# A change to a kernel

A Trainium2 kernel in Tile for eight cores. Each change is traced through the code before it is run; then its result is given, and at the end why.

## The inputs

From the reference program:

~~~python
kernel_name = 'mk_vit_tower_postln_d1_tok_img1024_r4_1adfb1'
~~~

The reference program's inputs, by name, type and shape, before any split over the cores:

~~~text
x: bfloat16 [64, 3, 96, 96]
L0_tok_ln1_g: bfloat16 [768]
L0_tok_ln1_b: bfloat16 [768]
L0_tok_W_proj: bfloat16 [768, 256]
L0_tok_b_proj: bfloat16 [256]
L0_tok_ln2_g: bfloat16 [256]
L0_tok_ln2_b: bfloat16 [256]
L0_tok_cls_token: bfloat16 [1, 1, 256]
L0_tok_pos_emb: bfloat16 [1, 37, 256]
L0_attn_Wq: bfloat16 [256, 256]
L0_attn_bq: bfloat16 [256]
L0_attn_Wk: bfloat16 [256, 256]
L0_attn_bk: bfloat16 [256]
L0_attn_Wv: bfloat16 [256, 256]
L0_attn_bv: bfloat16 [256]
L0_attn_Wo: bfloat16 [256, 256]
L0_attn_bo: bfloat16 [256]
L0_ffn_W_qkv: bfloat16 [256, 768]
L0_ffn_b_qkv: bfloat16 [768]
L0_ffn_W_gate: bfloat16 [256, 8]
L0_ffn_b_gate: bfloat16 [8]
L0_ffn_W_experts: bfloat16 [8, 256, 256]
L0_ffn_b_experts: bfloat16 [8, 256]
~~~

## The kernel

This version passes the check below. Lines that stand in the diff are not repeated here, as marked.

~~~python
import numpy as np
import ml_dtypes
import concourse.bass as bass
import concourse.tile as tile
from concourse import mybir
BF = mybir.dt.bfloat16
F32 = mybir.dt.float32
ALU = mybir.AluOpType
# ... lines 9 to 14 stand in the diff
    c = np.zeros((128, 128 + 5 * 74), np.float32)
    c[:, :128] = np.eye(128)
    for u, base in enumerate((0, 64)):
        for j in range(37):
            c[base + j, 128 + (2 * u) * 74 + j] = 1.0
            c[base + j, 128 + (2 * u + 1) * 74 + 37 + j] = 1.0
    for j in range(74):
        c[j % 37, 128 + 4 * 74 + j] = 1.0
        c[37 + (j % 37 == 0), 128 + 4 * 74 + j] = 1.0
    return c.astype(ml_dtypes.bfloat16)
def kernel(tc, ins, outs):
    nc = tc.nc
    out = outs[0]
    V, S, P, T, Y = nc.vector, nc.scalar, nc.gpsimd, nc.tensor, nc.sync
    cst_d = nc.inline_tensor(_consts(), "cst_tab")
    from contextlib import ExitStack
    es = ExitStack()
    with es:
        W = es.enter_context(tc.sbuf_pool(name="wts", bufs=1))
        wk = es.enter_context(tc.sbuf_pool(name="work", bufs=2))
# ... lines 35 to 44 stand in the diff
        b1 = W.tile([128, 6], BF, name="b1")
        cst = W.tile([128, 128 + 370], BF, name="cst")
        x = ins["x"]
        ones = W.tile([128, 128], BF, name="ones")
        V.memset(ones[:], 1.0)
        warm = W.tile([128, 512], BF, name="warm")
        V.memset(warm[:], 0.0)
        wb = bank(1)
        for _ in range(NWARM):
            T.matmul(wb[:], ones[:], warm[:], start=True, stop=True)
        GB = W.tile([128, 6, 96], BF, name="GB")
        V.memset(GB[:], 0.0)
        xv = x[:, :, :, :].rearrange("(q b) c (h ph) w -> q (b c h) (ph w)", q=2, ph=16)
        Y.dma_start(out=X3[:, 0, :], in_=xv[0])
        S.dma_start(out=cst[:], in_=cst_d[:, :])
        S.dma_start(out=Wr[:].rearrange("p f c e -> p f (c e)"),
                    in_=ins["L0_tok_W_proj"][:, :].rearrange("(f p c) e -> p f (c e)", f=2, c=3))
        S.preload_act_table_set("natural_log_exp_and_others")
        Y.dma_start(out=g1[:].rearrange("p (f c) -> p f c", f=2),
                    in_=ins["L0_tok_ln1_g"][:].rearrange("(f p c) -> p f c", f=2, c=3), allow_slow_non_contiguous=True)
        Y.dma_start(out=X3[:, 1, :], in_=xv[1])
        Y.dma_start(out=b1[:].rearrange("p (f c) -> p f c", f=2),
                    in_=ins["L0_tok_ln1_b"][:].rearrange("(f p c) -> p f c", f=2, c=3), allow_slow_non_contiguous=True)
        ident = cst[:, 0:128]
        sel = [cst[:, 128 + 74 * i:128 + 74 * (i + 1)] for i in range(4)]
        araw = []
        for n in ("Wq", "Wk", "Wv", "Wo"):
            t = W.tile([128, 2, 256], BF, name="raw" + n)
            Y.dma_start(out=t[:], in_=ins["L0_attn_" + n][:, :].rearrange("(o p) i -> p o i", p=128))
            araw.append(t)
        ROWS = W.tile([128, 4, 256], BF, name="ROWS")
        V.memset(ROWS[:], 0.0)
        bprow, bqrow, bq2row, borow = [ROWS[:, i, :] for i in range(4)]
        bgrow = W.tile([128, 8], BF, name="bgrow")
        V.memset(bgrow[:], 0.0)
        BE = W.tile([128, 256], BF, name="BE")
        V.memset(BE[:], 0.0)
        GPr = W.tile([39, 512], BF, name="GPr")
        V.memset(GPr[:], 0.0)
        P.dma_start(out=bprow[0:1], in_=ins["L0_tok_b_proj"][:].unsqueeze(0))
        P.dma_start(out=GPr[37:38, 0:256], in_=ins["L0_tok_ln2_g"][:].unsqueeze(0))
        P.dma_start(out=GPr[0:37, 256:512], in_=ins["L0_tok_pos_emb"][0])
        P.dma_start(out=GPr[37:38, 256:512], in_=ins["L0_tok_ln2_b"][:].unsqueeze(0))
        P.dma_start(out=GPr[38:39, 256:512], in_=ins["L0_tok_cls_token"][0])
        Y.dma_start(out=bqrow[0:1], in_=ins["L0_attn_bq"][:].unsqueeze(0))
        Y.dma_start(out=borow[0:1], in_=ins["L0_attn_bo"][:].unsqueeze(0))
        bvc = W.tile([128, 2], BF, name="bvc")
        Y.dma_start(out=bvc[:], in_=ins["L0_attn_bv"][:].rearrange("(o p) -> p o", p=128), allow_slow_non_contiguous=True)
        Wf = W.tile([128, 2, 768], BF, name="Wf")
        Y.dma_start(out=Wf[:], in_=ins["L0_ffn_W_qkv"][:, :].rearrange("(o p) i -> p o i", p=128))
        Y.dma_start(out=bq2row[0:1], in_=ins["L0_ffn_b_qkv"][0:256].unsqueeze(0))
        Wg = W.tile([128, 2, 8], BF, name="Wg")
        Y.dma_start(out=Wg[:], in_=ins["L0_ffn_W_gate"][:, :].rearrange("(o p) i -> p o i", p=128), allow_slow_non_contiguous=True)
        Y.dma_start(out=bgrow[0:1], in_=ins["L0_ffn_b_gate"][:].unsqueeze(0))
        Y.dma_start(out=BE[0:8, :], in_=ins["L0_ffn_b_experts"][:, :])
        Y.dma_start(out=BE[8:9, :], in_=ins["L0_ffn_b_qkv"][512:768].unsqueeze(0))
        We = W.tile([128, 8, 2, 256], BF, name="We")
        for e in range(0, 8, 2):
            Y.dma_start(out=We[:, e:e + 2].rearrange("p e o f -> p (e o) f"),
                        in_=ins["L0_ffn_W_experts"][e:e + 2].rearrange("e (o p) f -> p (e o) f", p=128))
        XT = [W.tile([128, 6, 2, 74], BF, name=f"XT{q}") for q in range(2)]
        for q in range(2):
            V.memset(XT[q][:, :, :, 0:74:37], 0.0)
        eps5 = W.tile([128, 1], F32, name="eps5")
        V.memset(eps5[:], 1e-5)
        R = W.tile([96, 4, 74], BF, name="R")
        P.memset(R[64:96], 1.0)
        e32 = W.tile([96, 96], BF, name="e32")
        P.memset(e32[:], 0.0)
        P.memset(e32[0:1, 32:33], 1.0)
        e32c = W.tile([96, 1], BF, name="e32c")
        P.memset(e32c[:], 0.0)
        P.memset(e32c[32:33, :], 1.0)
        g1f = W.tile([128, 6], F32, name="g1f")
        P.tensor_copy(g1f[:], g1[:])
        P.tensor_scalar(GB[:, :, 0:1], g1[:].unsqueeze(2), -1.0, None, op0=ALU.mult)
        P.tensor_copy(GB[:, :, 32:33], b1[:].unsqueeze(2))
        WqM = W.tile([128, 2, 4, 128], BF, name="WqM")
        P.memset(WqM[:], 0.0)
        def mask_cols(dst, par):
            return dst.rearrange("p (f two) (g r) -> p f two g r", two=2, r=32)[:, :, par, :, par * 16:par * 16 + 16]
        def head_cols(src, par):
            return src.rearrange("p (f g r) -> p f g r", f=2, r=32)[:, :, :, par * 16:par * 16 + 16]
        Wr6 = Wr[:].rearrange("p f c e -> p (f c) e")
        vps, epsvs = [None, None], [None, None]
        Wp = W.tile([128, 6, 256], BF, name="Wp")
        CB = W.tile([96, 256], BF, name="CB")
        Xw = [W.tile([72, 6, 256], BF, name=f"Xw{q}") for q in range(2)]
        SQ = [W.tile([128, 6, 148], BF, name=f"sq{q}") for q in range(2)]
        XF = [t[:].rearrange("p j u t -> p j (u t)") for t in XT]
        def x_windows(q):
            V.tensor_copy(Xw[q][:].rearrange("p w (a r) -> p w a r", a=16), X3[:, q, :].rearrange("p (a w r) -> p w a r", a=16, w=6))
        def x_transpose(q):
            tiles = []
            for f in range(2):
                t = bank(q)
                tb = t[:, 0:216].bitcast(BF)
                for w in range(6):
                    T.transpose(tb[:, w * 72:(w + 1) * 72], Xw[q][:, w, f * 128:(f + 1) * 128], ident[0:72, 0:72])
                tiles.append(tb)
            return tiles
        def x_evac(q, tiles):
            for f in range(2):
                src_ = tiles[f].rearrange("p (w b c h) -> p c b h w", w=6, b=4, c=3)
                dst_ = XT[q][:, 3 * f:3 * f + 3].rearrange("p c u (b t) -> p c (u b) t", b=2)[:, :, :, 1:37].rearrange("p c b (h w) -> p c b h w", w=6)
                (V.tensor_copy, S.copy)[f](dst_, src_)
            xa, sa = XF[q], SQ[q]
            V.tensor_tensor(sa[:, 0:3], xa[:, 0:3], xa[:, 0:3], op=ALU.mult)
            S.square(sa[:, 3:6], xa[:, 3:6])
        def x_sums(q):
            sp = bank(q)
            for k in range(2):
                for j in range(6):
                    T.matmul(sp[0:64, k * 148:(k + 1) * 148], ones[:, 0:64], (XF[q], SQ[q])[k][:, j, :],
                             start=(j == 0), stop=(j == 5))
            return sp
        def x_stats(q, sp):
            Rq = R[:, 2 * q:2 * q + 2, :].rearrange("p a b -> p (a b)")
            m2 = wk.tile([64, 148], F32, name="m2")
            S.activation(m2[:], sp[0:64, 0:148], ACT.Square, scale=1.0 / 768)
            V.tensor_scalar(Rq[0:32], sp[0:32, 0:148], 1.0 / 768, None, op0=ALU.mult)
            var = wk.tile([64, 148], F32, name="var")
            V.scalar_tensor_tensor(var[:], sp[0:64, 148:296], 1.0 / 768, m2[:], op0=ALU.mult, op1=ALU.subtract)
            lnv = wk.tile([64, 148], F32, name="lnv")
            S.activation(lnv[32:64], var[32:64], ACT.Ln, bias=eps5[32:64])
            S.activation(Rq[32:64], lnv[32:64], ACT.Exp, scale=0.5)
        def x_proj(q):
            vps[q] = vp = bank(q)
            for pr in range(2):
                for j in range(6):
                    T.matmul(vp[0:74, pr * 256:(pr + 1) * 256], XT[q][:, j, pr, :], Wp[:, j, :], start=(j == 0 and pr == 0), stop=False)
        def x_bias(q):
            vp = vps[q]
            for pr in range(2):
                T.matmul(vp[0:74, pr * 256:(pr + 1) * 256], R[:, 2 * q + pr, :], CB[:], start=False, stop=(pr == 1))
            stp = bank(q)
            for u in range(2):
                T.matmul(stp[0:74, u:u + 1], R[:, 2 * q + u, :], e32c[:], start=True, stop=True)
# ... lines 183 to 225 stand in the diff
            P.memset(t[:], 0.0)
            for par in range(2):
                P.tensor_copy(mask_cols(t[:], par), head_cols(src, par))
            BQ.append(t)
        Wq2M = W.tile([128, 2, 4, 128], BF, name="Wq2M")
        P.memset(Wq2M[:], 0.0)
# ... lines 232 to 267 stand in the diff
            for u in range(2):
# ... lines 269 to 287 stand in the diff
                self.li, self.xT, self.wq, self.wk, self.wv, self.bq = li, xT, wq, wk_, wv, bq
                self.V = W.tile([128, 4, 16, 17], BF, name=f"V{li}")
                P.memset(self.V[:, :, :, 16:17], 1.0)
                self.Pt = []
                for q in range(2):
# ... lines 293 to 443 stand in the diff
            eq = every[:, q].rearrange("p r a e -> p r (a e)")
            with tc.collective(replica_groups=[list(range(8))], shared_outs=[eq], sems=1) as cc:
                (recv,) = cc.sems
                inc = cc.remote_dma_broadcast_einops(eq, fin[:, 2 * q:2 * q + 2].rearrange("p a e -> p (a e)"),
                                                     remote_sem=recv, repeat="R p f -> S p R f")
# ... lines 449 to 454 stand in the diff
~~~

## The check

Each version is built for the chip and then run in the instruction-level simulator with its race detector on. The run must end, and the outputs must be finite and agree with the reference within bounds. A version can fail by a data race, a semaphore race, a deadlock, NaN or inf, wrong values, a read of memory that it has not written, or a refusal by the build. The simulator fills memory that was never written with NaN and refuses most reads of bytes that still belong to an earlier tile. Tile gives a tile its slot at its first write; tiles of one tag take their slots in the order in which the code first writes them, while other ready work may be reordered; a deadlock over slots is found when the kernel is built.

## Change 1, to the kernel above

~~~diff
--- before.py
+++ after.py
@@ -9,6 +9,7 @@
 ACT = mybir.ActivationFunctionType
 AX = mybir.AxisListType
 NWARM = 6
+LAG = 3.0
 def input_shard_spec():
     return {"x": (("core_a", "core_b", "hbm"), None, None, None)}
 def _consts():
@@ -35,10 +36,6 @@
         ps = es.enter_context(tc.psum_pool(name="ps", bufs=4))
         def bank(q):
             return ps.tile([128, 512], F32, name=f"ps{q}", tag=f"ps{q}", bufs=4)
-        def fill(q, dep, n):
-            b = bank(q)
-            for _ in range(n):
-                T.matmul(b[:, 0:dep.free_size()], ones[:], dep, start=True, stop=True)
         X3 = W.tile([72, 2, 1536], BF, name="X3")
         Wr = W.tile([128, 2, 3, 256], BF, name="Wr")
         g1 = W.tile([128, 6], BF, name="g1")
@@ -183,43 +180,14 @@
             epsv = wk.tile([74, 2], F32, name="epsv")
             S.activation(epsv[:], stp[0:74, 0:2], ACT.Square, scale=float(np.sqrt(1e-5)))
             epsvs[q] = epsv
-        ET = mybir.EngineType
-        with tc.manual_schedule(engines={ET.PE, ET.DVE, ET.Activation}):
-            x_windows(0)
-            t0 = x_transpose(0)
-            x_windows(1)
-            x_evac(0, t0)
-            t1 = x_transpose(1)
-            sp0 = x_sums(0)
-            x_evac(1, t1)
-            cb = bank(1)
-            T.matmul(cb[0:96, 0:256], e32[:], bprow[0:96], start=True, stop=False)
-            for j in range(6):
-                V.tensor_scalar(Wp[:, j, :], Wr6[:, j, :], g1f[:, j:j + 1], None, op0=ALU.mult)
-                T.matmul(cb[0:96, 0:256], GB[:, j, :], Wr6[:, j, :], start=False, stop=(j == 5))
-            x_stats(0, sp0)
-            S.copy(CB[:], cb[0:96, 0:256])
-            x_proj(0)
-            x_bias(0)
-            sp1 = x_sums(1)
-            x_stats(1, sp1)
-            x_proj(1)
-            x_bias(1)
         WkT = W.tile([128, 2, 256], BF, name="WkT")
         WvT = W.tile([128, 2, 256], BF, name="WvT")
         WoT = W.tile([128, 2, 256], BF, name="WoT")
-        for wi in range(4):
-            pt = bank(wi % 2)
-            ptb = pt[:, 0:256].bitcast(BF).rearrange("p (i o) -> p i o", i=2)
-            for it in range(2):
-                for o in range(2):
-                    T.transpose(ptb[:, it, o * 128:(o + 1) * 128], araw[wi][:, o, it * 128:(it + 1) * 128], ident)
-            if wi == 0:
-                for it in range(2):
-                    for par in range(2):
-                        S.copy(mask_cols(WqM[:, it], par), head_cols(ptb[:, it], par))
-            else:
-                S.copy([None, WkT, WvT, WoT][wi][:], ptb)
+        GP = W.tile([74, 512], BF, name="GP")
+        G2, PB = GP[:, 0:256], GP[:, 256:512]
+        boB = W.tile([74, 256], BF, name="boB")
+        bvb = W.tile([128, 2, 74], BF, name="bvb")
+        P.tensor_copy(bvb[:], bvc[:].unsqueeze(2).broadcast_to([128, 2, 74]))
         BQ = []
         for li, src in enumerate((bqrow, bq2row)):
             t = W.tile([128, 4, 128], BF, name=f"BQ{li}")
@@ -232,36 +200,56 @@
         for it in range(2):
             for par in range(2):
                 P.tensor_copy(mask_cols(Wq2M[:, it], par), head_cols(Wf[:, it, 0:256], par))
-        gp = bank(1)
-        T.matmul(gp[0:74, :], cst[0:39, 424:498], GPr[:], start=True, stop=True)
-        GP = W.tile([74, 512], BF, name="GP")
-        S.copy(GP[:], gp[0:74, :])
-        G2, PB = GP[:, 0:256], GP[:, 256:512]
-        pb = bank(0)
-        bvb = W.tile([128, 2, 74], BF, name="bvb")
-        P.tensor_copy(bvb[:], bvc[:].unsqueeze(2).broadcast_to([128, 2, 74]))
-        for it in range(2):
-            T.matmul(pb[0:74, 0:256], bvb[:, it, :], WoT[:, it, :], start=(it == 0), stop=False)
-        T.matmul(pb[0:74, 0:256], ones[:, 0:74], borow[:], start=False, stop=True)
-        boB = W.tile([74, 256], BF, name="boB")
-        S.copy(boB[:], pb[0:74, 0:256])
-        def ln(dst, src, eps):
-            st = wk.tile([74, 2, 6], F32, name="st", bufs=4)
-            mv = wk.tile([74, 2, 2], F32, name="mv", bufs=4)
-            for u in range(2):
-                V.bn_stats(st[:, u], src[:, u])
-            for u in range(2):
-                V.bn_aggr(mv[:, u], st[:, u])
-            l = wk.tile([74, 2], F32, name="l", bufs=4)
-            rs = wk.tile([74, 2], F32, name="rs", bufs=4)
-            if eps is None:
-                S.activation(l[:], mv[:, :, 1], ACT.Ln, bias=eps5[0:74])
+        ones2 = W.tile([128, 148], BF, name="ones2")
+        P.memset(ones2[:], 1.0)
+        def prep_w(wi, q):
+            pt = bank(q)
+            ptb = pt[:, 0:256].bitcast(BF).rearrange("p (i o) -> p i o", i=2)
+            for it in range(2):
+                for o in range(2):
+                    T.transpose(ptb[:, it, o * 128:(o + 1) * 128], araw[wi][:, o, it * 128:(it + 1) * 128], ident)
+            if wi == 0:
+                for it in range(2):
+                    for par in range(2):
+                        S.copy(mask_cols(WqM[:, it], par), head_cols(ptb[:, it], par))
             else:
-                V.tensor_tensor(l[:], mv[:, :, 1], eps, op=ALU.add)
-                S.activation(l[:], l[:], ACT.Ln)
-            S.activation(rs[:], l[:], ACT.Exp, scale=-0.5)
-            for u in range(2):
-                V.tensor_scalar(dst[:, u], src[:, u], mv[:, u, 0:1], rs[:, u:u + 1], op0=ALU.subtract, op1=ALU.mult)
+                S.copy([None, WkT, WvT, WoT][wi][:], ptb)
+        def prep_gp(q):
+            gp = bank(q)
+            T.matmul(gp[0:74, :], cst[0:39, 424:498], GPr[:], start=True, stop=True)
+            S.copy(GP[:], gp[0:74, :])
+        def prep_bo(q):
+            pb = bank(q)
+            for it in range(2):
+                T.matmul(pb[0:74, 0:256], bvb[:, it, :], WoT[:, it, :], start=(it == 0), stop=False)
+            T.matmul(pb[0:74, 0:256], ones[:, 0:74], borow[:], start=False, stop=True)
+            S.copy(boB[:], pb[0:74, 0:256])
+        class LN:
+            def __init__(self, dst, src, eps):
+                self.dst, self.src, self.eps = dst, src, eps
+            def stats(self):
+                st = wk.tile([74, 2, 6], F32, name="st", bufs=4)
+                self.mv = wk.tile([74, 2, 2], F32, name="mv", bufs=4)
+                for u in range(2):
+                    V.bn_stats(st[:, u], self.src[:, u])
+                for u in range(2):
+                    V.bn_aggr(self.mv[:, u], st[:, u])
+            def rstd(self):
+                mv = self.mv
+                l = wk.tile([74, 2], F32, name="l", bufs=4)
+                self.rs = rs = wk.tile([74, 2], F32, name="rs", bufs=4)
+                if self.eps is None:
+                    S.activation(l[:], mv[:, :, 1], ACT.Ln, bias=eps5[0:74])
+                else:
+                    V.tensor_tensor(l[:], mv[:, :, 1], self.eps, op=ALU.add)
+                    S.activation(l[:], l[:], ACT.Ln)
+                S.activation(rs[:], l[:], ACT.Exp, scale=-0.5)
+            def apply(self):
+                rs, mv = self.rs, self.mv
+                nm = wk.tile([74, 1], F32, name="nmr", bufs=4)
+                V.scalar_tensor_tensor(nm[:], mv[:, 1, 0:1], -1.0, rs[:, 1:2], op0=ALU.mult, op1=ALU.mult)
+                V.tensor_scalar(self.dst[:, 0], self.src[:, 0], mv[:, 0, 0:1], rs[:, 0:1], op0=ALU.subtract, op1=ALU.mult)
+                S.activation(self.dst[:, 1], self.src[:, 1], ACT.Identity, scale=rs[:, 1:2], bias=nm[:])
         def transpose_to(dst, src, q):
             t = bank(q)
             tb = t[:, 0:148].bitcast(BF).rearrange("p (u f q) -> p u f q", u=2, f=2)
@@ -269,19 +257,15 @@
                 for ft in range(2):
                     T.transpose(tb[:, u, ft, :], src[:, u, ft * 128:(ft + 1) * 128], ident[0:74, 0:74])
             S.copy(dst, tb)
-        def rows(t, u):
-            return t[0:74, u * 256:(u + 1) * 256]
+        def pairs(t):
+            return t[0:74].rearrange("p (u e) -> p u e", u=2)
         h_tm = W.tile([74, 4, 256], BF, name="h_tm")
         hres = W.tile([74, 4, 256], BF, name="hres")
         hT = W.tile([128, 4, 2, 74], BF, name="hT")
-        for q in range(2):
-            zn = wk.tile([74, 2, 256], BF, name="zn")
-            ln(zn[:], vps[q][0:74].rearrange("p (u e) -> p u e", u=2), epsvs[q][:])
-            hq = h_tm[:, 2 * q:2 * q + 2, :]
-            V.tensor_tensor(zn[:], zn[:], G2.unsqueeze(1).broadcast_to([74, 2, 256]), op=ALU.mult)
-            V.tensor_tensor(hq, zn[:], PB.unsqueeze(1).broadcast_to([74, 2, 256]), op=ALU.add)
-            P.tensor_tensor(hres[:, 2 * q:2 * q + 2, :], hq, boB[:].unsqueeze(1).broadcast_to([74, 2, 256]), op=ALU.add)
-            transpose_to(hT[:, 2 * q:2 * q + 2], hq, q)
+        h2 = W.tile([74, 4, 256], BF, name="h2")
+        h2T = W.tile([128, 4, 2, 74], BF, name="h2T")
+        fin = W.tile([74, 4, 256], BF, name="fin")
+        RZ = [W.tile([128, 2, 2, 16], F32, name=f"RZ{q}") for q in range(2)]
         PAD = 32
         class Attn:
             def __init__(self, li, xT, wq, wk_, wv, bq):
@@ -293,151 +277,203 @@
                     t = W.tile([128, 1184 + PAD], BF, name=f"Pt{li}{q}")
                     P.memset(t[:, 1184:], 1.0)
                     self.Pt.append(t)
+                self.QK = [W.tile([128, 6, 2, 74], BF, name=f"QK{li}{q}") for q in range(2)]
                 self.A = [[W.tile([128, 256], BF, name=f"A{li}{q}{a}") for a in range(2)] for q in range(2)]
-            def scores(self, q):
-                QK = W.tile([128, 6, 2, 74], BF, name=f"QK{self.li}{q}")
+                self.sb = [None, None]
+            def qk(self, q, half):
                 xq = self.xT[:, 2 * q:2 * q + 2]
-                for half in range(2):
-                    qk = bank(q)
-                    for k, s in enumerate(((0, 1, 4), (2, 3, 5))[half]):
-                        o_ = qk[:, k * 148:(k + 1) * 148].rearrange("p (u c) -> p u c", u=2)
-                        if s < 4:
-                            T.matmul(qk[:, k * 148:(k + 1) * 148], self.bq[:, s, :], ones2[:], start=True, stop=False)
-                        for it in range(2):
-                            w_ = self.wq[:, it, s, :] if s < 4 else self.wk[:, it, (s - 4) * 128:(s - 3) * 128]
-                            T.matmul(o_, w_, xq[:, :, it, :], start=(it == 0 and s >= 4), stop=(it == 1))
-                    (V.tensor_copy if half == 0 else S.copy)(
-                        QK[:, 3 * half:3 * half + 3].rearrange("p s u c -> p (s u c)"), qk[:, 0:444])
-                vp_ = bank(q)
-                for u in range(2):
+                t = bank(q)
+                for k in range(3):
+                    o_ = t[:, k * 148:(k + 1) * 148].rearrange("p (u c) -> p u c", u=2)
+                    s = 2 * half + k
+                    if k < 2:
+                        T.matmul(t[:, k * 148:(k + 1) * 148], self.bq[:, s, :], ones2[:], start=True, stop=False)
                     for it in range(2):
-                        T.matmul(vp_[0:64, u * 256:(u + 1) * 256], xq[:, u, it, 0:64], self.wv[:, it, :], start=(it == 0), stop=(it == 1))
+                        w_ = self.wq[:, it, s, :] if k < 2 else self.wk[:, it, half * 128:(half + 1) * 128]
+                        T.matmul(o_, w_, xq[:, :, it, :], start=(it == 0 and k == 2), stop=(it == 1))
+                (S.copy, V.tensor_copy)[half](self.QK[q][:, 3 * half:3 * half + 3].rearrange("p s u c -> p (s u c)"), t[:, 0:444])
+            def v(self, q):
+                xq = self.xT[:, 2 * q:2 * q + 2]
+                t = bank(q)
+                for u in range(2):
                     for it in range(2):
-                        T.matmul(vp_[64:101, u * 256:(u + 1) * 256], xq[:, u, it, 37:74], self.wv[:, it, :], start=(it == 0), stop=(it == 1))
-                V.tensor_copy(self.V[0:101, 2 * q:2 * q + 2, :, 0:16], vp_[0:101].rearrange("p (u h d) -> p u h d", u=2, h=16))
+                        T.matmul(t[0:64, u * 256:(u + 1) * 256], xq[:, u, it, 0:64], self.wv[:, it, :], start=(it == 0), stop=(it == 1))
+                    for it in range(2):
+                        T.matmul(t[64:101, u * 256:(u + 1) * 256], xq[:, u, it, 37:74], self.wv[:, it, :], start=(it == 0), stop=(it == 1))
+                S.copy(self.V[0:101, 2 * q:2 * q + 2, :, 0:16], t[0:101].rearrange("p (u h d) -> p u h d", u=2, h=16))
+            def scores(self, q, ft, D=None):
+                if ft == 0:
+                    self.sb[q] = [bank(q) for _ in range(4)]
+                sb, QK, last = self.sb[q], self.QK[q], D is None
+                for i_ in (range(3), range(3, 4)):
+                    for u, i in [(u, i) for u in range(2) for i in i_]:
+                        r = slice(32 * i, 32 * i + 32)
+                        c = slice((u * 2 + ft) * 74, (u * 2 + ft) * 74 + 74)
+                        T.matmul(sb[i][0:64, c], QK[r, 3 * ft + 2, u, 0:64],
+                                 QK[r, 3 * ft:3 * ft + 2, u, 0:37], start=True, stop=last, tile_position=(32 * i, 0))
+                        if not last:
+                            T.matmul(sb[i][0:64, c], ones[0:37, 0:64], D[i][0:37, c], start=False, stop=True, tile_position=(0, 0))
+                        T.matmul(sb[i][64:101, c], QK[r, 3 * ft + 2, u, 37:74],
+                                 QK[r, 3 * ft:3 * ft + 2, u, 37:74], start=True, stop=last, tile_position=(32 * i, 64))
+                        if not last:
+                            T.matmul(sb[i][64:101, c], ones[64:101, 0:37], D[i][64:101, c], start=False, stop=True, tile_position=(64, 64))
+            def exps(self, q):
+                for i in range(4):
+                    S.activation(self.Pt[q][0:101, i * 296:(i + 1) * 296], self.sb[q][i][0:101, 0:296], ACT.Exp, scale=0.25)
+            def row_max(self, q):
+                QK, D = self.QK[q], []
                 sb = [bank(q) for _ in range(4)]
-                for ft in range(2):
-                    for u in range(2):
-                        for i in range(4):
-                            r = slice(32 * i, 32 * i + 32)
-                            c0 = (u * 2 + ft) * 74
-                            T.matmul(sb[i][0:64, c0:c0 + 74], QK[r, 3 * ft + 2, u, 0:64],
-                                     QK[r, 3 * ft:3 * ft + 2, u, 0:37], start=True, stop=True, tile_position=(32 * i, 0))
-                            T.matmul(sb[i][64:101, c0:c0 + 74], QK[r, 3 * ft + 2, u, 37:74],
-                                     QK[r, 3 * ft:3 * ft + 2, u, 37:74], start=True, stop=True, tile_position=(32 * i, 64))
+                idq = wk.tile([128, 37], BF, name="idq", bufs=1)
+                V.tensor_tensor(idq[:], ident[:, 0:37], ident[:, 64:101], op=ALU.add)
                 for i in range(4):
-                    S.activation(self.Pt[q][0:101, i * 296:(i + 1) * 296], sb[i][0:101, 0:296], ACT.Exp, scale=0.25)
+                    r = slice(32 * i, 32 * i + 32)
+                    for g in range(8):
+                        u, ft, par = g // 4, (g // 2) % 2, g % 2
+                        T.matmul(sb[i][0:64, g * 37:(g + 1) * 37], QK[r, 3 * ft + par, u, 0:64],
+                                 QK[r, 3 * ft + 2, u, 0:37], start=True, stop=True, tile_position=(32 * i, 0))
+                        T.matmul(sb[i][64:101, g * 37:(g + 1) * 37], QK[r, 3 * ft + par, u, 37:74],
+                                 QK[r, 3 * ft + 2, u, 37:74], start=True, stop=True, tile_position=(32 * i, 64))
+                    mx = wk.tile([128, 8], F32, name="mx")
+                    V.tensor_reduce(mx[0:101], sb[i][0:101, 0:296].rearrange("p (g k) -> p g k", g=8), axis=AX.X, op=ALU.max)
+                    V.tensor_scalar(mx[0:101], mx[0:101], -1.0, None, op0=ALU.mult)
+                    d = wk.tile([128, 296], BF, name=f"D{i}", bufs=1)
+                    V.tensor_tensor(d[0:101].rearrange("p (g k) -> p g k", g=8), mx[0:101].unsqueeze(2).broadcast_to([101, 8, 37]),
+                                    idq[0:101].unsqueeze(1).broadcast_to([101, 8, 37]), op=ALU.mult)
+                    D.append(d)
+                return D
             def pv(self, q):
                 Pt = self.Pt[q]
-                bk = [bank(q), bank(q)]
-                for h in range(16):
-                    for ab in range(2):
-                        kb = 64 * ab
-                        for u in range(2):
-                            M = 64 if u == 0 else 37
-                            ft, i, par = h // 8, (h % 8) // 2, h % 2
-                            off = i * 296 + (u * 2 + ft) * 74 + par * 37
-                            T.matmul(bk[ab][64 * u:64 * u + M, h * 17:h * 17 + 17], Pt[kb:kb + 37, off:off + M],
-                                     self.V[kb:kb + 37, 2 * q + u, h, :], start=True, stop=True, tile_position=(kb, 64 * u))
+                self.bk = bk = [bank(q), bank(q)]
+                for i in range(4):
+                    for ft in range(2):
+                        for par in range(2):
+                            h = 8 * ft + 2 * i + par
+                            for ab in range(2):
+                                for u in range(2):
+                                    kb, M = 64 * ab, (64, 37)[u]
+                                    off = i * 296 + (u * 2 + ft) * 74 + par * 37
+                                    T.matmul(bk[ab][64 * u:64 * u + M, h * 17:h * 17 + 17], Pt[kb:kb + 37, off:off + M],
+                                             self.V[kb:kb + 37, 2 * q + u, h, :], start=True, stop=True, tile_position=(kb, 64 * u))
+            def norm(self, q):
                 for ab in range(2):
-                    ov = bk[ab][:, 0:272].rearrange("p (h d) -> p h d", h=16)
-                    rz = wk.tile([128, 16], F32, name="rz", bufs=4)
-                    V.reciprocal(rz[0:101], ov[0:101, :, 16])
+                    ov = self.bk[ab][:, 0:272].rearrange("p (h d) -> p h d", h=16)
+                    rz = RZ[q][0:101, self.li, ab]
+                    V.reciprocal(rz, ov[0:101, :, 16])
                     V.tensor_tensor(self.A[q][ab][0:101, :].rearrange("p (h d) -> p h d", h=16), ov[0:101, :, 0:16],
-                                    rz[0:101].unsqueeze(2).broadcast_to([101, 16, 16]), op=ALU.mult)
-        ones2 = W.tile([128, 148], BF, name="ones2")
-        P.memset(ones2[:], 1.0)
+                                    rz.unsqueeze(2).broadcast_to([101, 16, 16]), op=ALU.mult)
         at1 = Attn(0, hT, WqM, WkT, WvT, BQ[0])
-        h2 = W.tile([74, 4, 256], BF, name="h2")
-        h2T = W.tile([128, 4, 2, 74], BF, name="h2T")
         at2 = Attn(1, h2T, Wq2M, Wf[:, :, 256:512], Wf[:, :, 512:768], BQ[1])
-        def proj(q):
-            A = at1.A[q]
-            t = bank(q)
-            tv = t[:, 0:296].rearrange("p (u f q) -> p u f q", u=2, f=2)
-            for u in range(2):
-                for ft in range(2):
-                    for ab in range(2):
-                        T.matmul(tv[:, u, ft, :], A[ab][0:101, ft * 128:(ft + 1) * 128], sel[2 * u + ab][0:101], start=(ab == 0), stop=(ab == 1))
-            aT = wk.tile([128, 2, 2, 74], BF, name="aT")
-            S.copy(aT[:], tv)
-            r_ = bank(q)
-            for u in range(2):
-                T.matmul(rows(r_, u), ident[0:74, 0:74], hres[:, 2 * q + u, :], start=True, stop=False)
-                for it in range(2):
-                    T.matmul(rows(r_, u), aT[:, u, it, :], WoT[:, it, :], start=False, stop=(it == 1))
-            h2q = h2[:, 2 * q:2 * q + 2, :]
-            ln(h2q, r_[0:74].rearrange("p (u e) -> p u e", u=2), None)
-            transpose_to(h2T[:, 2 * q:2 * q + 2], h2q, q)
-        def gate(q):
-            lg = bank(q)
-            m8 = wk.tile([74, 2, 8], F32, name="m8")
-            nm = wk.tile([74, 2], F32, name="nm")
-            ex = wk.tile([74, 2, 8], F32, name="ex")
-            sm = wk.tile([74, 2], F32, name="sm")
-            em = wk.tile([74, 2, 8], F32, name="em")
-            lv = lg[0:74, 0:16].rearrange("p (u e) -> p u e", u=2)
-            for u in range(2):
-                for it in range(2):
-                    T.matmul(lv[:, u], h2T[:, 2 * q + u, it, :], Wg[:, it, :], start=(it == 0), stop=False)
-                T.matmul(lv[:, u], ones[:, 0:74], bgrow[:], start=False, stop=True)
-            for u in range(2):
-                V.max(m8[:, u], lv[:, u])
-            V.tensor_scalar(nm[:], m8[:, :, 0], -1.0, None, op0=ALU.mult)
-            for u in range(2):
-                S.activation(ex[:, u], lv[:, u], ACT.Exp, bias=nm[:, u:u + 1], accum_out=sm[:, u:u + 1])
-            V.reciprocal(sm[:], sm[:])
-            for u in range(2):
-                V.scalar_tensor_tensor(em[:, u], lv[:, u], m8[:, u, 1:2], ex[:, u], op0=ALU.is_ge, op1=ALU.mult)
-            C = wk.tile([74, 2, 128], BF, name="C")
-            P.memset(C[:], 0.0)
-            P.memset(C[:, :, 8:9], 1.0)
-            for u in range(2):
-                V.tensor_scalar(C[:, u, 0:8], em[:, u], sm[:, u:u + 1], None, op0=ALU.mult)
-            xs = W.tile([128, 2, 8, 2, 74], BF, name=f"xs{q}")
-            Cb = W.tile([128, 2, 9, 74], BF, name=f"Cb{q}")
-            for u in range(2):
-                cbp = [bank(q), bank(q)]
+        Cs = [W.tile([74, 2, 128], BF, name=f"C{q}") for q in range(2)]
+        for q in range(2):
+            P.memset(Cs[q][:], 0.0)
+            P.memset(Cs[q][:, :, 8:9], 1.0)
+        class Stream:
+            def __init__(self, q):
+                self.q = q
+                self.sl = slice(2 * q, 2 * q + 2)
+                self.zn = W.tile([74, 2, 256], BF, name=f"zn{q}")
+                self.xs = W.tile([128, 2, 8, 2, 74], BF, name=f"xs{q}")
+                self.Cb = W.tile([128, 2, 9, 74], BF, name=f"Cb{q}")
+                self.flag = W.tile([1, 1], mybir.dt.int32, name=f"flag{q}")
+            def e_stats(self):
+                self.ln = LN(self.zn[:], pairs(vps[self.q]), epsvs[self.q][:])
+                self.ln.stats()
+            def ln_rstd(self):
+                self.ln.rstd()
+            def ln_apply(self):
+                self.ln.apply()
+            def e_h(self):
+                zn, hq = self.zn, h_tm[:, self.sl, :]
+                V.tensor_tensor(zn[:], zn[:], G2.unsqueeze(1).broadcast_to([74, 2, 256]), op=ALU.mult)
+                V.tensor_tensor(hq, zn[:], PB.unsqueeze(1).broadcast_to([74, 2, 256]), op=ALU.add)
+            def e_res(self):
+                hq = h_tm[:, self.sl, :]
+                P.tensor_tensor(hres[:, self.sl, :], hq, boB[:].unsqueeze(1).broadcast_to([74, 2, 256]), op=ALU.add)
+            def e_T(self):
+                transpose_to(hT[:, self.sl], h_tm[:, self.sl, :], self.q)
+            def sel_T(self):
+                q, A = self.q, at1.A[self.q]
+                t = bank(q)
+                tv = t[:, 0:296].rearrange("p (u f q) -> p u f q", u=2, f=2)
+                for u in range(2):
+                    for ft in range(2):
+                        for ab in range(2):
+                            T.matmul(tv[:, u, ft, :], A[ab][0:101, ft * 128:(ft + 1) * 128], sel[2 * u + ab][0:101], start=(ab == 0), stop=(ab == 1))
+                self.aT = wk.tile([128, 2, 2, 74], BF, name="aT")
+                S.copy(self.aT[:], tv)
+            def res(self):
+                self.r_ = bank(self.q)
+                for u in range(2):
+                    T.matmul(pairs(self.r_)[:, u], ident[0:74, 0:74], hres[:, 2 * self.q + u, :], start=(u == 0), stop=False)
+            def wo(self):
+                for u in range(2):
+                    for it in range(2):
+                        T.matmul(pairs(self.r_)[:, u], self.aT[:, u, it, :], WoT[:, it, :], start=False, stop=(u + it == 2))
+                self.ln = LN(h2[:, self.sl, :], pairs(self.r_), None)
+            def ln_stats(self):
+                self.ln.stats()
+            def h2_T(self):
+                transpose_to(h2T[:, self.sl], h2[:, self.sl, :], self.q)
+            def g_logits(self):
+                q = self.q
+                lg = bank(q)
+                self.lv = lg[0:74, 0:16].rearrange("p (u e) -> p u e", u=2)
+                for u in range(2):
+                    for it in range(2):
+                        T.matmul(self.lv[:, u], h2T[:, 2 * q + u, it, :], Wg[:, it, :], start=(it == 0), stop=False)
+                    T.matmul(self.lv[:, u], ones[:, 0:74], bgrow[:], start=False, stop=True)
+            def g_soft(self):
+                lv = self.lv
+                m8 = wk.tile([74, 2, 8], F32, name="m8")
+                nm = wk.tile([74, 2], F32, name="nm")
+                ex = wk.tile([74, 2, 8], F32, name="ex")
+                sm = wk.tile([74, 2], F32, name="sm")
+                em = wk.tile([74, 2, 8], F32, name="em")
+                for u in range(2):
+                    V.max(m8[:, u], lv[:, u])
+                V.tensor_scalar(nm[:], m8[:, :, 0], -1.0, None, op0=ALU.mult)
+                for u in range(2):
+                    S.activation(ex[:, u], lv[:, u], ACT.Exp, bias=nm[:, u:u + 1], accum_out=sm[:, u:u + 1])
+                self.m8, self.ex, self.sm, self.em = m8, ex, sm, em
+            def g_comb(self):
+                lv, m8, ex, sm, em = self.lv, self.m8, self.ex, self.sm, self.em
+                V.reciprocal(sm[:], sm[:])
+                for u in range(2):
+                    V.scalar_tensor_tensor(em[:, u], lv[:, u], m8[:, u, 1:2], ex[:, u], op0=ALU.is_ge, op1=ALU.mult)
+                for u in range(2):
+                    V.tensor_scalar(Cs[self.q][:, u, 0:8], em[:, u], sm[:, u:u + 1], None, op0=ALU.mult)
+            def g_bcast(self, u):
+                C = Cs[self.q]
+                cbp = [bank(self.q), bank(self.q)]
                 for e in range(9):
                     w_ = C[:, u, e:e + 1].broadcast_to([74, 128]) if e < 8 else C[:, u]
                     T.matmul(cbp[e // 5][:, (e % 5) * 74:(e % 5 + 1) * 74], w_, ident[0:74, 0:74], start=True, stop=True)
-                S.copy(Cb[:, u, 0:5], cbp[0][:, 0:370].rearrange("p (e c) -> p e c", e=5))
-                S.copy(Cb[:, u, 5:9], cbp[1][:, 0:296].rearrange("p (e c) -> p e c", e=4))
-                V.tensor_tensor(xs[:, u], Cb[:, u, 0:8].unsqueeze(2).broadcast_to([128, 8, 2, 74]),
-                                h2T[:, 2 * q + u].unsqueeze(1).broadcast_to([128, 8, 2, 74]), op=ALU.mult)
-            return Cb, xs
-        fin = W.tile([74, 4, 256], BF, name="fin")
-        def moe(q, Cb, xs):
-            xo = wk.tile([128, 2, 2, 74], BF, name="xo")
-            fm = [bank(q), bank(q)]
-            for ft in range(2):
+                S.copy(self.Cb[:, u, 0:5], cbp[0][:, 0:370].rearrange("p (e c) -> p e c", e=5))
+                S.copy(self.Cb[:, u, 5:9], cbp[1][:, 0:296].rearrange("p (e c) -> p e c", e=4))
+            def g_xs(self, u):
+                V.tensor_tensor(self.xs[:, u], self.Cb[:, u, 0:8].unsqueeze(2).broadcast_to([128, 8, 2, 74]),
+                                h2T[:, 2 * self.q + u].unsqueeze(1).broadcast_to([128, 8, 2, 74]), op=ALU.mult)
+            def moe(self, ft):
+                q = self.q
+                if ft == 0:
+                    self.xo = wk.tile([128, 2, 2, 74], BF, name="xo")
                 fs = slice(ft * 128, (ft + 1) * 128)
-                T.matmul(fm[ft][:, 0:148], BE[:, fs], Cb[:, :, 8, :], start=True, stop=False)
+                fm = bank(q)
+                T.matmul(fm[:, 0:148], BE[:, fs], self.Cb[:, :, 8, :], start=True, stop=False)
                 for e in range(8):
                     for it in range(2):
-                        T.matmul(fm[ft][:, 0:148], We[:, e, it, fs], xs[:, :, e, it, :], start=False, stop=False)
+                        T.matmul(fm[:, 0:148], We[:, e, it, fs], self.xs[:, :, e, it, :], start=False, stop=False)
                 for u in range(2):
                     for ab in range(2):
-                        T.matmul(fm[ft][:, u * 74:(u + 1) * 74], at2.A[q][ab][0:101, fs], sel[2 * u + ab][0:101], start=False, stop=(u + ab == 2))
-                V.tensor_tensor(xo[:, :, ft, :], fm[ft][:, 0:148].rearrange("p (u t) -> p u t", u=2), h2T[:, 2 * q:2 * q + 2, ft, :], op=ALU.add)
-            r_ = bank(q)
-            rb = r_[0:74, 0:256].bitcast(BF).rearrange("p (u e) -> p u e", u=2)
-            for u in range(2):
-                for ft in range(2):
-                    T.transpose(rb[:, u, ft * 128:(ft + 1) * 128], xo[:, u, ft, :], ident)
-            ln(fin[:, 2 * q:2 * q + 2], rb, None)
-        for q in range(2):
-            at1.scores(q)
-        for q in range(2):
-            at1.pv(q)
-        for q in range(2):
-            proj(q)
-        gx = []
-        for q in range(2):
-            at2.scores(q)
-            gx.append(gate(q))
-        for q in range(2):
-            at2.pv(q)
+                        T.matmul(fm[:, u * 74:(u + 1) * 74], at2.A[q][ab][0:101, fs], sel[2 * u + ab][0:101], start=False, stop=(u + ab == 2))
+                V.tensor_tensor(self.xo[:, :, ft, :], fm[:, 0:148].rearrange("p (u t) -> p u t", u=2), h2T[:, self.sl, ft, :], op=ALU.add)
+            def o_T(self):
+                r_ = bank(self.q)
+                rb = r_[0:74, 0:256].bitcast(BF).rearrange("p (u e) -> p u e", u=2)
+                for u in range(2):
+                    for ft in range(2):
+                        T.transpose(rb[:, u, ft * 128:(ft + 1) * 128], self.xo[:, u, ft, :], ident)
+                self.ln = LN(fin[:, self.sl], rb, None)
         every = W.tile([74, 2, 8, 2, 256], BF, name="every")
         ov = out[:, :, :].rearrange("(r a two) t e -> a (two t) r e", r=8, two=2)
         def gather(q):
@@ -449,6 +485,73 @@
                 cc.wait_inc(recv, inc, acquire=[eq])
             for u in range(2):
                 (Y, S)[u].dma_start(out=ov[2 * q + u], in_=every[:, q, :, u])
-        for q in range(2):
-            moe(q, *gx[q])
-            gather(q)
+        ET = mybir.EngineType
+        st = [Stream(q) for q in range(2)]
+        def steps(q, t):
+            s = st[q]
+            L = []
+            def add(dt, fn, *a):
+                L.append((t + dt, q, fn, a))
+            add(0.0, s.e_stats)
+            add(1.0, s.ln_rstd)
+            add(1.7, s.ln_apply)
+            add(2.4, s.e_h)
+            add(3.2, s.e_T)
+            for a, b in ((at1, 4.1), (at2, 14.4)):
+                add(b, a.qk, q, 0)
+                add(b + 0.6, a.v, q)
+                add(b + 1.1, a.qk, q, 1)
+                add(b + 1.5, a.scores, q, 0)
+                add(b + 1.9, a.scores, q, 1)
+                add(b + 2.4, a.exps, q)
+                add(b + 3.0, a.pv, q)
+                add(b + 4.4, a.norm, q)
+            add(5.5, s.e_res)
+            add(8.4, s.res)
+            add(9.5, s.sel_T)
+            add(10.4, s.wo)
+            add(11.2, s.ln_stats)
+            add(12.2, s.ln_rstd)
+            add(12.9, s.ln_apply)
+            add(13.5, s.h2_T)
+            add(14.5, s.g_logits)
+            add(15.1, s.g_soft)
+            add(15.9, s.g_comb)
+            add(18.0, s.g_bcast, 0)
+            add(18.1, s.g_bcast, 1)
+            add(19.2, s.g_xs, 0)
+            add(19.5, s.g_xs, 1)
+            add(20.5, s.moe, 0)
+            add(20.6, s.moe, 1)
+            add(22.9, s.o_T)
+            add(23.5, s.ln_stats)
+            add(24.5, s.ln_rstd)
+            add(25.2, s.ln_apply)
+            add(25.8, gather, q)
+            return L
+        with tc.manual_schedule(engines={ET.PE, ET.DVE, ET.Activation}):
+            x_windows(0)
+            t0 = x_transpose(0)
+            x_evac(0, t0)
+            x_windows(1)
+            sp0 = x_sums(0)
+            t1 = x_transpose(1)
+            x_evac(1, t1)
+            cb = bank(1)
+            T.matmul(cb[0:96, 0:256], e32[:], bprow[0:96], start=True, stop=False)
+            x_stats(0, sp0)
+            for j in range(6):
+                V.tensor_scalar(Wp[:, j, :], Wr6[:, j, :], g1f[:, j:j + 1], None, op0=ALU.mult)
+                T.matmul(cb[0:96, 0:256], GB[:, j, :], Wr6[:, j, :], start=False, stop=(j == 5))
+            S.copy(CB[:], cb[0:96, 0:256])
+            x_proj(0)
+            x_bias(0)
+            prep_gp(1)
+            sp1 = x_sums(1)
+            x_stats(1, sp1)
+            x_proj(1)
+            x_bias(1)
+            L = steps(0, 0.0) + steps(1, LAG)
+            L += [(1.2, 0, prep_w, (0, 0)), (1.8, 0, prep_w, (1, 0)), (3.3, 0, prep_w, (2, 0)), (5.0, 0, prep_w, (3, 1)), (5.2, 0, prep_bo, (1,))]
+            for _, _, fn, a in sorted(L, key=lambda x: x[0]):
+                fn(*a)
~~~

### Trace

1. The hunks, in order.
- `LAG = 3.0` is added.
- `fill` is removed.
- The scheduled prologue moves to the end, and the weight transposes, `GP` and `boB` preparation become `prep_w`, `prep_gp`, `prep_bo`. `ones2` and `bvb` move up.
- `ln` becomes class `LN`. Its second half is applied on ScalarE with a new tile `nmr`.
- `rows` becomes `pairs`. `h2`, `h2T`, `fin` move up, and `RZ` is new.
- `Attn` splits into `qk`, `v`, `scores`, `exps`, `pv`, `norm`. `row_max` is added.
- `proj`, `gate`, `moe` become methods of `Stream`, with `zn`, `xs`, `Cb`, `C` in pool `W` and a `flag` tile.
- The driver sorts timed steps of both streams under `manual_schedule` for PE, DVE and Activation. Tags `ps0` and `ps1` keep four banks each.

2. Removed names. Is `fill`, `ln` or `rows` still called? Every former `ln(...)` call is now an `LN(...)`, every `rows(r_, u)` is `pairs(self.r_)[:, u]`, and `fill` has no caller in the printed lines. `row_max` is never added to `L`, so `D is None` holds and `last` is True in every `scores` call. `flag` is never written or read, so it never takes a slot.

3. Prologue on `ps0`: two transpose tiles, `sp0`, `vps[0]`, `stp`. The transposes are drained by `x_evac(0, t0)`, which stands before `x_sums(0)`. On `ps1`: `wb`, two transpose tiles, `cb` make four, then `gp`, `sp1`, `vps[1]`, `stp`. `gp` waits for one earlier release, and `wb` has no reader. `cb` leaves by `S.copy(CB[:], ...)` before `x_proj(0)`. Each later allocation has its releasing reads earlier in the code, so no cycle forms.

4. Weights by sorted time. `prep_w(0,0)` is at 1.2, `prep_w(1,0)` at 1.8, `prep_w(2,0)` at 3.3, `prep_w(3,1)` at 5.0, `prep_bo(1)` at 5.2. Readers: `qk` half 0 at 4.1 reads `WqM` and `WkT`; `v` at 4.7 reads `WvT`; `prep_bo` reads `WoT` after 5.0; `e_res` at 5.5 reads `boB`; `e_h` at 2.4 reads `GP`, written by `prep_gp(1)` before the steps. Every read follows its write in the code.

5. State shared between streams. Is `self.bk` overwritten, being one attribute per `Attn` and not per `q`? For `at1`: `pv(0)` at 7.1, `norm(0)` at 8.5, `pv(1)` at 10.1, `norm(1)` at 11.5. For `at2`: 17.4, 18.8, 20.4, 21.8. With a lag of 3.0 against a gap of 1.4 the attribute is read before it is replaced. `sb`, `QK`, `A`, `RZ` are indexed by `q`. `self.ln` is rebuilt at `wo` (10.4) after the first `ln_apply` (1.7), and in `o_T` (22.9) after the second (12.9).

6. Bank slots of stream 0, attention 1. `vps[0]` is released at 1.7. `e_T`, `prep_w`, `qk`, `v` are each evacuated inside their own step. `scores(0,0)` at 5.6 takes all four `ps0` banks, and their releasers, the copies of `qk` and `v`, stand earlier, as does the copy of `prep_w(2,0)`. `exps` at 6.5 frees them. `pv` takes two, `res` at 8.4 a third, which it keeps until `ln_apply` at 12.9. `norm` at 8.5 frees two, `sel_T` uses one. At most four are live.

7. Attention 2 is tighter. `g_logits` at 14.5 takes `lg`, which is read until `g_comb` at 15.9. `scores(0, 0)` at 14.4 + 1.5 = 15.9 needs four banks, and on a tie the stable sort keeps it ahead of `g_comb`, since the attention entries are added first. Does PE wait for a slot that only a later instruction frees? The loop `for i_ in (range(3), range(3, 4))` writes banks 0 to 2 first. `sb[3]` then waits for `lg`, whose last reads are on DVE in `g_comb`.
 `g_comb` needs `m8`, `ex`, `sm` from `g_soft` at 15.1, and what stands before it on DVE and ACT (`qk` copies, stream 1's `ln_rstd` at 15.2) depends on PE work issued earlier than 15.9. `ln_apply(1)`, also at 15.9, depends on `wo(1)` at 13.4. The engines have separate streams, so DVE reaches `g_comb` while PE waits. The cycle does not close. Stream 1 at 18.9 repeats this on `ps1`; `norm(0)` at 18.8 precedes it on DVE and needs `pv(0)` at 17.4.

8. Later banks. `pv` at 17.4 holds two until `norm` at 18.8. `g_bcast(0)` at 18.0 takes the other two, and `g_bcast(1)` at 18.1 needs two more. These are freed by the `S.copy` pair of `g_bcast(0)`, which stands earlier. `moe(0)` and `moe(1)` take one each, and `o_T` one until 25.2. No wait points backwards.

9. Accumulation in `res`. `start=(u == 0)` for `u=0`, then `u=1` with `start=False` in the other 256 columns. The Trainium skill's page on PSUM says a first-flag matmul clears the bits of the whole 2 KiB bank over the quadrants written. Both outputs cover rows 0 to 73, so `u=1` finds clear bits and overwrites. `wo` adds to both and stops at `u + it == 2`. No other matmul starts a group in that bank, so the partial sums survive. In `scores`, every product is complete with its own `start=True`, so clearing bits costs nothing.

10. Row tiles. In `scores` bank `sb[i]` receives only row tile `32 * i`, at column tiles 0 and 64. In `pv` bank `bk[ab]` receives only row tile `64 * ab`. No bank gets writes from two row tiles. The reordered `pv` has `h = 8 * ft + 2 * i + par`, which inverts the removed `h // 8, (h % 8) // 2, h % 2`. First trip: h=0, off 0. Middle: i=2, ft=0, par=1, u=0 gives h=5, off 629. Last: h=15, u=1, off 888+222+37=1147, and M=37 ends at 1184. All those columns are written by `exps`.

11. `qk`: half 0 gives s=0,1 and key block 0; half 1 gives s=2,3 and key columns 128 to 255. These equal the old `(0, 1, 4), (2, 3, 5)`.

12. `LN.apply`. `nm` = mean × -1 × rstd, and Identity computes rs·x − mean·rs, the same value as subtract then multiply. The scale and bias operands are [74,1] per-partition values, which the ScalarE page of the Trainium skill permits, with Identity a filler function in every table set. For `o_T` the source is a bf16 read of PSUM, permitted on that engine. DVE reads `src[:, 0]` and ACT `src[:, 1]` of one bank: a collision? They are accesses of one tile by two engines in one bank, which Tile serialises.

13. Work tiles. `mv`, `l`, `rs`, `nmr` have four slots and lifetimes under 2 units. `aT` lives 9.5 to 10.4, `m8` to `em` 15.1 to 15.9, `xo` 20.5 to 22.9 across two slots. Stream 1 takes the second `xo` at 23.5. `Cs` is zeroed on GpSimd with column 8 set to one before DVE fills columns 0 to 7. SBUF growth is small: `RZ` adds 512 bytes for both streams, and `zn` and `C` change pools.

14. `gather(0)` at 25.8 puts `S.dma_start` into the fixed ACT order ahead of stream 1's `ln_rstd` at 27.5. Can cores wait on each other? Each core's send needs its own `fin` of stream 0, finished at 25.2, and no ACT work behind the DMA. So the wait is likely met. The collective's behaviour inside `manual_schedule` is not shown by any printed line.

15. Weighing. No fault was found on any printed line. The riskiest new access is the first write of `sb[3]` while `lg` is live; it closes because `g_comb` on DVE depends on nothing that PE issues after that write. What remains is the collective now inside the manual schedule. The forecast is that the version passes.

Verdict before the run: it passes the check (chance of passing: 80 in 100).

### Result

The version passed the check.

## Why change 1 passed

A near version deadlocked:

~~~text
concourse.bass_interp.DeadlockException: Deadlock detected!
Tile ps0_516 (needed by I-517, InstMatmult from kernel.py::300) is waiting for a slot of tag 'ps0' (without tag= or offset=, a tile's tag is its name) of pool 'ps' (bufs=4); all of that tag's slots are held by ps0_488, ps0_489, ps0_490, ps0_491.
If the tiles on a line above must be live at the same time, raise bufs= for their tag or give some of them another tag.
Core 0, ins I-518, InstMatmult from kernel.py::300 deadlocked waiting for instruction I-517, InstMatmult from kernel.py::300 to start in instruction I-518
[cut]
~~~

From that version to this one:

~~~diff
--- before.py
+++ after.py
@@ -292,5 +292,5 @@
                         w_ = self.wq[:, it, s, :] if k < 2 else self.wk[:, it, half * 128:(half + 1) * 128]
                         T.matmul(o_, w_, xq[:, :, it, :], start=(it == 0 and k == 2), stop=(it == 1))
-                (V.tensor_copy, S.copy)[half](self.QK[q][:, 3 * half:3 * half + 3].rearrange("p s u c -> p (s u c)"), t[:, 0:444])
+                (S.copy, V.tensor_copy)[half](self.QK[q][:, 3 * half:3 * half + 3].rearrange("p s u c -> p (s u c)"), t[:, 0:444])
             def v(self, q):
                 xq = self.xT[:, 2 * q:2 * q + 2]
@@ -306,6 +306,6 @@
                     self.sb[q] = [bank(q) for _ in range(4)]
                 sb, QK, last = self.sb[q], self.QK[q], D is None
-                for u in range(2):
-                    for i in range(4):
+                for i_ in (range(3), range(3, 4)):
+                    for u, i in [(u, i) for u in range(2) for i in i_]:
                         r = slice(32 * i, 32 * i + 32)
                         c = slice((u * 2 + ft) * 74, (u * 2 + ft) * 74 + 74)
@@ -387,4 +387,6 @@
                 V.tensor_tensor(zn[:], zn[:], G2.unsqueeze(1).broadcast_to([74, 2, 256]), op=ALU.mult)
                 V.tensor_tensor(hq, zn[:], PB.unsqueeze(1).broadcast_to([74, 2, 256]), op=ALU.add)
+            def e_res(self):
+                hq = h_tm[:, self.sl, :]
                 P.tensor_tensor(hres[:, self.sl, :], hq, boB[:].unsqueeze(1).broadcast_to([74, 2, 256]), op=ALU.add)
             def e_T(self):
@@ -498,11 +500,12 @@
             for a, b in ((at1, 4.1), (at2, 14.4)):
                 add(b, a.qk, q, 0)
-                add(b + 0.6, a.qk, q, 1)
-                add(b + 1.1, a.scores, q, 0)
-                add(b + 1.5, a.v, q)
+                add(b + 0.6, a.v, q)
+                add(b + 1.1, a.qk, q, 1)
+                add(b + 1.5, a.scores, q, 0)
                 add(b + 1.9, a.scores, q, 1)
                 add(b + 2.4, a.exps, q)
                 add(b + 3.0, a.pv, q)
                 add(b + 4.4, a.norm, q)
+            add(5.5, s.e_res)
             add(8.4, s.res)
             add(9.5, s.sel_T)
~~~

The place most likely to break is `scores`: `self.sb[q] = [bank(q) for _ in range(4)]` takes every slot of its tag, and only `exps` releases them. The rule, from the code and the stated check, is that under the manual schedule PE keeps code order, so once all four score banks are written to, PE may write no other new bank of that tag before it has made the last write to at least one of them, which that bank's activation in `exps` needs. Here `add(b + 0.6, a.v, q)` stands before `add(b + 1.5, a.scores, q, 0)`. For stream 0, the calls from 5.6 through 6.0 to 6.5 request nothing else from `ps0`.

The near version put `a.scores, q, 0` at b + 1.1, `a.v` at b + 1.5, the second `scores` at b + 1.9 and `exps` at b + 2.4. Counting from the hunk headers, the named line is the first `T.matmul` of `v`. Its tile ps0_516 waits while ps0_488 to ps0_491 hold the tag. These are the score banks: of the steps that are called, only the list in `scores` makes four tiles of `ps0` in a row. `exps` reads columns that the second `scores` writes, and that call stands behind `v` on PE, so the cycle closes while building.

The near version also read `boB` inside `e_h` at 2.4, ahead of `prep_bo` at 5.2; `e_res` at 5.5 mends the order. What that would have done alone is not run. The two-range loop lets three score banks be written for both `u` before `sb[3]`.

On a chip. No chip run of this version is shown, and a pass in the simulator leaves that open.

The trace in hindsight. The forecast was right. Step 6 decided it: "their releasers, the copies of `qk` and `v`, stand earlier", then `exps` "frees them"; this is exactly what the near version lacks. Step 4 closed the `boB` order with 5.2 before 5.5. 

The pass settles step 7's doubt about `lg` and `sb[3]` at 15.9, a question of slots that the build decides, and in the simulator step 14's open question on the collective in the manual schedule, which rested on no printed line. `cc.wait_inc` itself holds no engine; the later DMAs reading `every` wait for the count.

To carry over. When a kernel is recut into steps in fixed engine order, check for each step that takes all slots of a tag that no other request for that tag falls between it and the step that frees them, especially on the engine that must still produce the freeing step's input.
